# A change to a kernel

A Trainium2 kernel in raw Bass. Each change is traced through the code before it is run; then its result is given, and at the end why.

## The inputs

From the reference program:

~~~python
kernel_name = 'mk_adj_resnorm_d4_adj_r2_e2d566'
~~~

The reference program's inputs, by name, type and shape:

~~~text
x: float32 [4096, 128]
adj: float32 [4096, 4096]
L0_gnn_W_in: float32 [128, 128]
L0_gnn_W_out: float32 [128, 128]
L1_gnn_t: float32 [1]
L1_gnn_alpha: float32 [1]
L1_gnn_W: float32 [128, 128]
L1_gnn_b: float32 [128]
L2_gnn_W0: float32 [3, 128, 128]
L2_gnn_b0: float32 [128]
L2_gnn_W1: float32 [3, 128, 128]
L2_gnn_b1: float32 [128]
L3_gnn_beta1: float32 [1]
L3_gnn_beta2: float32 [1]
~~~

## The kernel

This version passes the check below. Parts that the changes do not touch are left out, as marked.

~~~python
import concourse.bass as bass
from concourse import mybir
from contextlib import ExitStack
def build_gnn_stack(nc, x, adj, w_in, w_out, alpha, w1t, b1, w2a, b2a, w2b, b2b, beta1, beta2, out):
    fp32 = mybir.dt.float32
    fp32r = mybir.dt.float32r
    ALU = mybir.AluOpType
    ACT = mybir.ActivationFunctionType
    AX = mybir.AxisListType
    P = 128
    N, D = x.shape
    NT = N // P
    Q = 32
    NA = P // Q
    RANGE = N // NA
    CH = 512
    NCH = N // CH
    TPC = CH // P
    GR = CH // Q
    NU = 8
    QC = RANGE // NU
    SETS = QC // Q
    TILE = SETS * CH
    ORDER = (0, 2, 1, 4, 3, 6, 5, 7)
    LR = 4
    SR = 4
    HR = 2
    WR = 2
    FR = 4
    OC = N // 2
    OT = 2
    NO = NT // OT
    EPS = 1e-5
    NEG = -1e9
    LEAK = 0.3
    NORM_MIN2 = 1e-24
    KINDS = ["in", "l1", "cheb1", "cheb2", "cheb1", "cheb2f"]
    RES_PASSES = [1, 5]
    AGG_DVE = [1, 3, 5]
    X_PASSES = [0, 1, 3, 5]
    LN_PASSES = [0, 1, 5]
    ELU_PASSES = [3, 5]
    FOLD_PASSES = [0, 1, 2, 3, 4]
    def nth(passes, p, k):
        return NCH * passes.index(p) + k
    ctx = ExitStack()
    with ctx:
        def sb(name, shape, dt=fp32):
            return ctx.enter_context(nc.sbuf_tensor(name, shape, dt))
        def sem(name):
            return ctx.enter_context(nc.semaphore(name))
# ... lines 52 to 60 left out
        with nc.sbuf_tensor("ring", [P, FR, N], fp32) as ring:
# ... lines 62 to 65 left out
        with ExitStack() as passes_ctx:
            def sb_a(name, shape, dt=fp32):
                return passes_ctx.enter_context(nc.sbuf_tensor(name, shape, dt))
            xt = sb_a("xt", [P, N])
            t1t = sb_a("t1t", [P, N])
            with nc.sbuf_tensor("tring", [P, SR, SETS, CH], fp32) as tring:
                pass
            low_ring = sb_a("low_ring", [P, SR, SETS, CH], fp32r)
            with nc.sbuf_tensor("x_first", [P, 2, NT, D], fp32) as x_first:
# ... lines 75 to 119 left out
        x1_d = nc.dram_tensor("x1_d", [N, D], fp32, kind="Internal").ap()
        x2_d = nc.dram_tensor("x2_d", [N, D], fp32, kind="Internal").ap()
        x3_d = nc.dram_tensor("x3_d", [N, D], fp32, kind="Internal").ap()
        h_d = nc.dram_tensor("h_d", [N, D], fp32, kind="Internal").ap()
        hk_d = nc.dram_tensor("hk_d", [P, N], fp32, kind="Internal").ap()
        psum = ctx.enter_context(nc.psum_tensor("psum", [P, 8, CH], fp32))
# ... lines 126 to 133 left out
        def split_tile(u):
            return tring[:, u // 2 % SR]
        def low_tile(u):
            return low_ring[:, u // 2 % SR]
        def high_tile(u):
            return high_ring[:, u // 2 % HR]
        def whole_tile(u):
            return whole_ring[:, u // 2 % WR]
        loaded = [sem(f"loaded{i}") for i in range(FR)]
# ... lines 143 to 155 left out
        high_made = sem("high_made")
        low_made = sem("low_made")
        mm_done = sem("mm_done")
        x_high = sem("x_high")
        x_split = sem("x_split")
        x_whole = sem("x_whole")
        xr_in = [sem("xr_in0"), sem("xr_in1")]
        xr_used = sem("xr_used")
        ys_high = sem("ys_high")
        ys_low = sem("ys_low")
        x_stored = sem("x_stored")
        agg_act = sem("agg_act")
        agg_dve = sem("agg_dve")
        y_ready = sem("y_ready")
        y_used = sem("y_used")
        post = sem("post")
# ... lines 172 to 174 left out
        rstd_ready = sem("rstd_ready")
        ss_ready = sem("ss_ready")
        rn_ready = sem("rn_ready")
        ys_ready = sem("ys_ready")
        ns_ready = sem("ns_ready")
        xn_copied = sem("xn_copied")
        folded = sem("folded")
        folded_whole = sem("folded_whole")
        x_ready = sem("x_ready")
        xt_done = sem("xt_done")
        s_ready = sem("s_ready")
        s_masked = sem("s_masked")
        a_loaded = [[sem(f"a_loaded{i}_{q}") for q in range(4)] for i in range(FR)]
        masked = sem("masked")
# ... lines 189 to 221 left out
        def pairs(eng, body):
            body(0, 0)
            body(1, 1)
            with eng.Fori(1, NCH // 2) as m:
                body(m * 2, 0)
                body(m * 2 + 1, 1)
        def before(passes, p, k):
            whole = NCH * len([q for q in passes if q < p])
            return whole + k if p in passes else whole
        def wait_apart(eng, semaphore, value):
            eng.wait_ge(semaphore, value)
            eng.sem_inc(carried, 1)
        def wait_some(eng, semaphore, value):
            if not (isinstance(value, int) and value <= 0):
                eng.wait_ge(semaphore, value)
        def attention(eng, step):
            for tt in range(4):
                step(0, tt, True, tt >= 2, False)
            with eng.Fori(1, NT // 4 - 1) as g:
                for tt in range(4):
                    step(g, tt, True, True, True)
            for tt in range(4):
                step(NT // 4 - 1, tt, True, True, True)
            for tt in range(4):
                step(NT // 4, tt, False, tt < 2, True)
        def next_tile(g, tt):
            return (g, tt + 1) if tt < 3 else (g + 1, 0)
        def pt_cut(w, tt):
            return (slice(None), slice(4 * w, 4 * w + 4), slice(tt % 2 * P, (tt % 2 + 1) * P))
        def row(ap):
            return ap.rearrange("p a d -> p (a d)")
        class Steps:
            def __init__(self, eng, semaphore, base):
                self.eng, self.semaphore, self.base, self.n = eng, semaphore, base, 0
            def inc(self, instruction):
                instruction.then_inc(self.semaphore, 1)
                self.n += 1
            def wait(self):
                self.eng.wait_ge(self.semaphore, self.base + self.n)
        block = ctx.enter_context(nc.Block())
        @block.sync
        def _(sp):
# ... lines 264 to 274 left out
            for p in range(6):
                with sp.Fori(0, NCH // 2) as m:
                    for kk in range(2):
                        for i in range(NU):
                            wait_apart(sp, transposed, m * (2 * NU) + (NU * (NCH * p + kk) + i + 1))
                            for a in range(NA):
                                c0 = RANGE * a + QC * ORDER[i]
                                src = adj[bass.ds(m * (2 * CH) + kk * CH, CH), c0:c0 + QC]
                                dst = load_ring[Q * a:Q * (a + 1), i % LR, :].rearrange("p (g c) -> p g c", c=QC)
                                sp.dma_start(dst, src.rearrange("(g q) c -> q g c", q=Q))\
                                  .then_inc(loaded[i % LR], 16)
                        if p in RES_PASSES:
                            sp.wait_ge(x_stored, 16 * NCH * (RES_PASSES.index(p) + 1))
                            wait_apart(sp, xr_used, m * 2 + (nth(RES_PASSES, p, kk) + 1))
                            x_d = x1_d if p == 1 else x2_d
                            sp.dma_start(xr[:, kk], x_d[bass.ds(m * (2 * CH) + kk * CH, CH), :]
                                         .rearrange("(t p) d -> p t d", p=P)).then_inc(xr_in[kk], 16)
            sp.wait_ge(mm_done, NU * NCH * 6 + NU)
            for layer in range(2):
                if layer == 1:
# ... lines 295 to 306 left out
        N_CONSTS = 11
        LOADS_O = 2 * NO // FR * 16
        @block.tensor
        def _(pe):
# ... lines 311 to 316 left out
            pe.wait_ge(consts, 16 * N_CONSTS)
            pe.wait_ge(x_in, 16 * (1 + NA))
            pe.wait_ge(ident_ready, 4)
            with pe.Fori(0, 2) as sweep:
# ... lines 321 to 331 left out
                for t in range(NT // 2):
                    nc.tensor.matmul(psum[:, t // TPC, t % TPC * D:(t % TPC + 1) * D],
                                     out_s[:, t * P:(t + 1) * P], w_out_s[:, :], start=True, stop=True)
                for t in range(NT // 2):
                    last = nc.tensor.matmul(psum[:, 4, t:t + 1], col_s[:, t * P:(t + 1) * P], ones[:, :],
                                            start=True, stop=True)
                last.then_inc(o_mm, 1)
            pe.wait_ge(o_res, 3)
            pe.wait_ge(x_split, 4)
            pe.wait_ge(x_whole, 16 * 4 * NA)
            for p in range(6):
                kind = KINDS[p]
                if p > 0:
                    pe.wait_ge(folded, 16 * NA * NCH * p)
                    pe.wait_ge(folded_whole, 16 * NA * NCH * p)
                def multiply(k, parity, u):
                    kk, t = divmod(u, TPC)
                    if u % 2 == 0:
                        pe.wait_ge(low_made, k * (NU // 2) + (NU // 2 * NCH * p + u // 2 + 1))
                        high, low = high_tile(u), low_tile(u)
                    else:
                        pe.wait_ge(transposed, k * NU + (NU * NCH * p + ORDER.index(u) + 1 + LR))
                        whole = whole_tile(u)
                    for s in range(SETS):
                        start, stop = u + s == 0, (u == NU - 1 and s == SETS - 1)
                        if u % 2 == 0:
                            x_high_part, x_low_part = (xp[:, p % 2, kk, s, t // 2, i, :] for i in range(2))
                            nc.tensor.matmul(psum[:, parity, :], x_high_part, high[:, s, :], start=start, stop=stop)
                            nc.tensor.matmul(psum[:, parity, :], x_high_part, low[:, s, :], start=False, stop=stop)
                            last = nc.tensor.matmul(psum[:, parity, :], x_low_part, high[:, s, :],
                                                    start=False, stop=stop)
                        else:
                            last = nc.tensor.matmul(psum[:, parity, :], xw[:, p % 2, kk, s, t // 2, :],
                                                    whole[:, s, :], start=start, stop=stop)
                    last.then_inc(mm_done, 1)
                def rows(k):
                    pe.wait_ge(agg_act, NCH * p + k + 1)
                    if p in AGG_DVE:
                        pe.wait_ge(agg_dve, nth(AGG_DVE, p, 0) + k + 1)
                    pe.wait_ge(y_used, NCH * p + k + 1)
                    for t in range(TPC):
                        o = psum[:, 2, t * D:(t + 1) * D]
                        cut = slice(t * P, (t + 1) * P)
                        if kind == "in":
                            last = nc.tensor.matmul(o, agg_s[:, cut], w_in_s[:, :], start=True, stop=True)
                        elif kind == "l1":
                            last = nc.tensor.matmul(o, agg_s[:, cut], w1_s[:, :], start=True, stop=True)
                        elif kind == "cheb1":
                            last = nc.tensor.transpose(o, agg_s[:, cut], ident[:, :])
                        else:
                            w = w2_s[:, (p - 3) // 2]
                            nc.tensor.matmul(o, st0[:, cut], w[:, 0, :], start=True, stop=False)
                            nc.tensor.matmul(o, st1[:, cut], w[:, 1, :], start=False, stop=False)
                            last = nc.tensor.matmul(o, agg_s[:, cut], w[:, 2, :], start=False, stop=True)
                    last.then_inc(y_ready, 1)
                def columns(k):
                    if p not in X_PASSES:
                        return
                    if p == 5:
                        pe.wait_ge(ns_ready, k + 1)
                    else:
                        pe.wait_ge(ys_ready, NCH * p + k + 1)
                    pe.wait_ge(xt_done, before(X_PASSES, p, k) + 1)
                    for t in range(TPC):
                        src = ns[:, t, :] if p == 5 else ys[:, t, :]
                        last = nc.tensor.transpose(psum[:, 3, t * P:(t + 1) * P], src, ident[:, :])
                    last.then_inc(x_ready, 1)
                def chunk(k, parity):
                    first = isinstance(k, int) and k == 0
                    for u in range(NU):
                        multiply(k, parity, u)
                        if u == 1 and not first:
                            rows(k - 1)
                    if not first:
                        columns(k - 1)
                pairs(pe, chunk)
                rows(NCH - 1)
                columns(NCH - 1)
            for layer in range(2):
                R0 = NT * layer
                G0 = NT // 2 * layer
                pe.wait_ge(k_split, 4 * (layer + 1))
                BLOCKS = ({0: 3, 2: 4, 4: 5, 6: 6, 7: 7}, {2: 0, 4: 1, 6: 2})
                def product(block):
                    for u in range(4 * block, 4 * block + 4):
                        for v, probs in ((v_h, pt_h), (v_h, pt_l), (v_l, pt_h)):
                            last = nc.tensor.matmul(psum[:, 6, 0:PT2], v[:, u, :], probs[:, u, :],
                                                    start=(u == 0 and v is v_h and probs is pt_h),
                                                    stop=(u == NT - 1 and v is v_l))
                    if block == 7:
                        last.then_inc(pv_done, 1)
                def step(g, tt, scores, back, ends):
                    if scores:
                        pe.wait_ge(ql_ready, g * 4 + (R0 + tt + 1))
                    for q in range(4):
# ... lines 427 to 440 left out
                        for w in (2 * q, 2 * q + 1):
# ... lines 442 to 455 left out
                            if ends and tt % 2 and w == 1:
                                G = g * 2 + (tt // 2 - 2)
# ... lines 458 to 473 left out
        SWEEP_STEPS = NO * OT + 4
        POST_STEPS = {"in": 2, "l1": 3, "cheb1": 0, "cheb2": 1, "cheb2f": 6}
        H_STEPS = (3, 6)
        @block.vector
        def _(ve):
# ... lines 479 to 484 left out
            ve.sem_inc(ev_low, 2)
            ve.wait_ge(x_in, 16 * (1 + NA))
            ve.wait_ge(consts, 16 * N_CONSTS)
            deg_c = psum[:, 4, 0:NT // 2]
# ... lines 489 to 547 left out
            def moments(steps, src, tiles):
                for t in range(tiles):
                    last = nc.vector.bn_stats(stats[:, t, :], src[:, t, :])
                steps.inc(last)
                wait_apart(ve, steps.semaphore, steps.base + steps.n)
                for t in range(tiles):
                    last = nc.vector.bn_aggr(mv[:, t, :], stats[:, t, :])
                steps.inc(last)
                steps.wait()
                nc.vector.tensor_scalar(var_s[:, 0:tiles], mv[:, 0:tiles, 1], EPS, None, ALU.add).then_inc(var_ready, 1)
            def transpose(p, k, i):
                u = ORDER[i]
                ve.wait_ge(loaded[i % LR], k * (32 * NA) + (LOADS_O + 16 * NA * (2 * NCH * p + i // LR + 1)))
                back = NU if u % 2 == 0 else 2 * WR
                ve.wait_ge(mm_done, k * NU + (NU * NCH * p + u + 1 - back + NU))
                dst = split_tile(u) if u % 2 == 0 else whole_tile(u)
                src = load_ring[:, i % LR, :].rearrange("p (g b q) -> p g b q", g=GR, q=Q)
                nc.vector.transpose(dst.rearrange("p b (g q) -> p g b q", q=Q), src).then_inc(transposed, 1)
            def pass_steps(p, post_base):
                kind = KINDS[p]
                def aggregate(k, parity):
                    if p not in AGG_DVE:
                        return
                    ve.wait_ge(xt_done, before(X_PASSES, p, 0) + 1)
                    cut = bass.ds(k * CH, CH)
                    if kind == "l1":
                        ve.wait_ge(agg_act, k + (NCH * p + 1))
                        ins = nc.vector.scalar_tensor_tensor(agg_s[:, :], xt[:, cut], om_a[:, :], agg_s[:, :],
                                                             ALU.mult, ALU.add)
                    else:
                        ve.wait_ge(mm_done, k * NU + (NU * (NCH * p + 2)))
                        ve.wait_ge(y_ready, k + (NCH * p + 1))
                        ins = nc.vector.scalar_tensor_tensor(agg_s[:, :], psum[:, parity, :], 2.0, xt[:, cut],
                                                             ALU.mult, ALU.subtract)
                    ins.then_inc(agg_dve, 1)
                def ys_free(k):
                    wait_some(ve, x_stored, before(LN_PASSES, p, k) * 16)
                    wait_some(ve, folded_whole, before(FOLD_PASSES, p, k) * (16 * NA))
                    if p == 5:
                        wait_some(ve, xn_copied, k)
                    wait_some(ve, folded, before(FOLD_PASSES, p, k) * (16 * NA))
                    wait_some(ve, x_ready, before(X_PASSES, p, k))
                def layernorm(k, p_index, src):
                    ve.wait_ge(rstd_ready, k + (p_index + 1))
                    for t in range(TPC):
                        last = nc.vector.tensor_scalar(ys[:, t, :], src[:, t, :], mv[:, t, 0:1],
                                                       rstd[:, t:t + 1], ALU.subtract, ALU.mult)
                    last.then_inc(ys_ready, 1)
                    high_part(k)
                def high_part(k):
                    if p in FOLD_PASSES:
                        ve.wait_ge(ys_ready, k + (NCH * p + 1))
                        nc.vector.tensor_copy(yp[:, :, 0, :], ys[:, 0:4:2, :]).then_inc(ys_high, 1)
                def residual(k, parity):
                    ve.wait_ge(xr_in[parity], k * 8 + (16 - 8 * parity + 8 * NCH * RES_PASSES.index(p)))
                def epilogue(k, parity, stage):
                    if stage == 0:
                        state[0] = Steps(ve, post, k * POST_STEPS[kind] + post_base)
                    steps = state[0]
                    seen = k + (NCH * p + 2)
                    if stage == 0:
# ... lines 609 to 618 left out
                        elif kind == "l1":
# ... lines 620 to 625 left out
                            ve.wait_ge(y_used, seen)
                            residual(k, parity)
                            steps.inc(nc.vector.scalar_tensor_tensor(rs[:, :, :], rs[:, :, :], 0.0,
                                                                     xr[:, parity], ALU.max, ALU.add))
                            steps.wait()
                            ve.sem_inc(xr_used, 1)
                            moments(steps, rs, TPC)
                        elif kind == "cheb1":
                            ys_free(k)
                            nc.vector.tensor_copy(ys[:, :, :].rearrange("p t d -> p (t d)"), psum[:, 2, :])\
                              .then_inc(ys_ready, 1)
                            high_part(k)
                            ve.sem_inc(y_used, 1)
                        else:
                            for t in range(TPC):
                                last = nc.vector.tensor_tensor(rs[:, t, :], psum[:, 2, t * D:(t + 1) * D],
                                                               b2_s[:, (p - 3) // 2, :], ALU.add)
                            last.then_inc(y_used, 1)
                            ve.wait_ge(y_used, seen)
                            if p == 5:
                                wait_some(ve, x_ready, before(X_PASSES, p, k))
                            nc.vector.tensor_scalar(ns[:, :, :], rs[:, :, :], 0.0, None, ALU.min).then_inc(elu_in, 1)
                            ve.wait_ge(elu_in, k + (before(ELU_PASSES, p, 0) + 1))
                            steps.inc(nc.vector.tensor_scalar(rs[:, :, :], rs[:, :, :], 0.0, None, ALU.max))
                    elif stage == 1:
                        if kind in ("in", "l1"):
                            ys_free(k)
                            layernorm(k, before(LN_PASSES, p, 0), rs)
                        elif kind == "cheb2":
                            ys_free(k)
                            steps.wait()
                            ve.wait_ge(elu_out, k + (before(ELU_PASSES, p, 0) + 1))
                            nc.vector.scalar_tensor_tensor(ys[:, :, :], ns[:, :, :], -1.0, rs[:, :, :],
                                                           ALU.add, ALU.add).then_inc(ys_ready, 1)
                            high_part(k)
                        elif kind == "cheb2f":
                            steps.wait()
                            ve.wait_ge(elu_out, k + (before(ELU_PASSES, p, 0) + 1))
                            steps.inc(nc.vector.scalar_tensor_tensor(rs[:, :, :], ns[:, :, :], -1.0, rs[:, :, :],
                                                                     ALU.add, ALU.add))
                            steps.wait()
                            residual(k, parity)
                            steps.inc(nc.vector.tensor_tensor(rs[:, :, :], rs[:, :, :], xr[:, parity], ALU.add))
                            steps.wait()
                            ve.sem_inc(xr_used, 1)
                            moments(steps, rs, TPC)
                    elif stage == 2 and kind == "cheb2f":
                        ys_free(k)
                        layernorm(k, before(LN_PASSES, p, 0), rs)
                        ve.wait_ge(ys_ready, k + (NCH * p + 1))
                        for t in range(TPC):
                            last = nc.vector.tensor_tensor_reduce(out=rs[:, t, :], in0=ys[:, t, :],
                                                                  in1=ys[:, t, :],
                                                                  scale=1.0, scalar=0.0, op0=ALU.mult, op1=ALU.add,
                                                                  accum_out=ss[:, t:t + 1])
                        steps.inc(last)
                        steps.wait()
                        nc.vector.tensor_scalar(ss[:, :], ss[:, :], NORM_MIN2, None, ALU.max).then_inc(ss_ready, 1)
                    elif stage == 3:
                        if kind == "cheb2f":
# ... lines 686 to 695 left out
            for p in range(6):
                last_aggregate, last_epilogue = aggregate, epilogue
                aggregate, epilogue = pass_steps(p, post_base)
                def chunk(k, parity):
                    for i in range(4):
                        transpose(p, k, i)
                    if isinstance(k, int) and k == 0:
                        if p > 0:
                            last_aggregate(NCH - 1, 1)
                            for stage in range(4):
                                last_epilogue(NCH - 1, 1, stage)
                        for i in range(4, NU):
                            transpose(p, k, i)
                        return
                    aggregate(k - 1, 1 - parity)
                    for i in range(4, NU - 1):
                        transpose(p, k, i)
                    epilogue(k - 1, 1 - parity, 0)
                    epilogue(k - 1, 1 - parity, 1)
                    transpose(p, k, NU - 1)
                    epilogue(k - 1, 1 - parity, 2)
                    epilogue(k - 1, 1 - parity, 3)
# ... lines 718 to 726 left out
            for layer in range(2):
                R0 = NT * layer
                G0 = NT // 2 * layer
                def mask(g, tt, q):
                    ve.wait_ge(a_loaded[tt][q], g * 16 + 16 * (NT // 4 * layer + 1))
                    part = ring[:, tt, q * 2 * CH:(q + 1) * 2 * CH]
                    nc.vector.tensor_scalar(part, part, 0.0, NEG, ALU.is_le, ALU.mult).then_inc(masked, 1)
                def query_low(g, tt):
                    ve.wait_ge(qh_ready, g * 4 + (R0 + tt + 1))
                    nc.vector.tensor_tensor(q_l[:, tt % 2, :], q_f[:, 1, :], q_h[:, tt % 2, :].bitcast(fp32),
                                            ALU.subtract).then_inc(ql_ready, 1)
                def values_low(part):
                    ve.wait_ge(v_high, 2 * layer + part + 1)
                    half = slice(part * (NT // 2), (part + 1) * (NT // 2))
                    nc.vector.tensor_tensor(v_l[:, half, :], xn[:, half, :], v_h[:, half, :].bitcast(fp32),
                                            ALU.subtract).then_inc(v_split, 1)
                def finish_rows(g, tt):
                    G = g * 2 + (tt // 2 - 2)
# ... lines 745 to 778 left out
                def finish_norm(g, tt):
                    G = g * 2 + (tt // 2 - 2)
# ... lines 781 to 837 left out
        def _(act):
# ... lines 839 to 855 left out
            act.dma_start(sc[:, 2:3], beta2.partition_broadcast(P)).then_inc(consts, 16)
            act.wait_ge(x_in, 16 * (1 + NA))
            for kk in range(2):
                for t in (0, 2):
# ... lines 860 to 878 left out
            act.wait_ge(consts, 16 * N_CONSTS)
            def high_part(p, k, u):
                act.wait_ge(transposed, k * NU + (NU * NCH * p + ORDER.index(u) + 1 + LR))
                act.wait_ge(mm_done, k * NU + (NU * NCH * p + u + 1 - 2 * HR + NU))
                nc.scalar.activation(high_tile(u), split_tile(u), ACT.Copy).then_inc(high_made, 1)
            def pass_steps(p):
                kind = KINDS[p]
                def stage(k, parity):
                    cut = bass.ds(k * CH, CH)
                    act.wait_ge(y_ready, k + (NCH * p + 1))
                    if kind in ("cheb2", "cheb2f"):
                        act.wait_ge(xt_done, before(X_PASSES, p, 0) + 1)
                        nc.scalar.activation(st0[:, :], xt[:, cut], ACT.Copy)
                        act.wait_ge(agg_act, NCH * p)
                        nc.scalar.activation(st1[:, :], t1t[:, cut], ACT.Copy).then_inc(agg_act, 1)
                        return
                    act.wait_ge(mm_done, k * NU + (NU * (NCH * p + 2)))
                    if kind == "l1":
                        nc.scalar.activation(agg_s[:, :], psum[:, parity, :], ACT.Identity, scale=sc[:, 0:1])\
                          .then_inc(agg_act, 1)
                    elif kind == "in":
                        nc.scalar.activation(agg_s[:, :], psum[:, parity, :], ACT.Copy).then_inc(agg_act, 1)
                    else:
                        wait_some(act, agg_act, NCH * p)
                        nc.scalar.activation(t1t[:, cut], psum[:, parity, :], ACT.Copy)
                        nc.scalar.activation(agg_s[:, :], psum[:, parity, :], ACT.Copy).then_inc(agg_act, 1)
                def elu(k):
                    if p in ELU_PASSES:
                        act.wait_ge(elu_in, k + (before(ELU_PASSES, p, 0) + 1))
                        nc.scalar.activation(ns[:, :, :], ns[:, :, :], ACT.Exp).then_inc(elu_out, 1)
                def columns(k):
                    if p in X_PASSES:
                        wait_apart(act, x_ready, k + (before(X_PASSES, p, 0) + 1))
                        nc.scalar.activation(xt[:, bass.ds(k * CH, CH)], psum[:, 3, :], ACT.Copy).then_inc(xt_done, 1)
                def rows_out(k):
                    act.wait_ge(ys_ready, NCH * p + k + 1)
                    if p in LN_PASSES:
                        x_d = (x1_d, x2_d, x3_d)[LN_PASSES.index(p)]
                        rows = x_d[k * CH:(k + 1) * CH, :].rearrange("(t p) d -> p t d", p=P)
                        act.dma_start(rows, ys[:, :, :]).then_inc(x_stored, 16)
                    if p in FOLD_PASSES:
                        m, kk = divmod(k, 2)
                        for s in range(NA):
                            act.dma_start(xw[Q * m:Q * (m + 1), (p + 1) % 2, kk, s], ys[Q * s:Q * (s + 1), 1:4:2, :])\
                              .then_inc(folded_whole, 16)
                return stage, elu, columns, rows_out
            stage, elu, columns, rows_out = None, None, None, None
            def last_chunk():
                columns(NCH - 2)
                stage(NCH - 1, 1)
                elu(NCH - 1)
                rows_out(NCH - 1)
                columns(NCH - 1)
            for p in range(6):
                def chunk(k, parity):
                    first = isinstance(k, int) and k == 0
                    high_part(p, k, 0)
                    high_part(p, k, 2)
                    if first:
                        if p > 0:
                            last_chunk()
                    else:
                        if not (isinstance(k, int) and k == 1):
                            columns(k - 2)
                        stage(k - 1, 1 - parity)
                    high_part(p, k, 4)
                    if not first:
                        elu(k - 1)
                    high_part(p, k, 6)
                    if not first:
                        rows_out(k - 1)
                chunk(0, 0)
                stage, elu, columns, rows_out = pass_steps(p)
                for k in range(1, NCH):
                    chunk(k, k % 2)
            last_chunk()
            act.wait_ge(xt_done, 4 * NCH + 1)
            act.wait_ge(xn_copied, NCH)
            for layer in range(2):
                R0 = NT * layer
                G0 = NT // 2 * layer
                if layer == 1:
# ... lines 961 to 964 left out
                def query_high(g, tt):
                    act.wait_ge(q_made, g * 4 + (R0 + tt + 1))
                    nc.scalar.activation(q_h[:, tt % 2, :], q_f[:, 1, :], ACT.Copy).then_inc(qh_ready, 1)
                def step(g, tt, scores, back, ends):
                    more = scores and not (isinstance(g, int) and g * 4 + tt == NT - 1)
                    exp = (scores or tt == 0) and not (isinstance(g, int) and g * 4 + tt == 0)
                    G = g * 2 + (tt // 2 - 2)
# ... lines 972 to 1006 left out
        def _(pool):
            nc.gpsimd.memset(ones[:, :], 1.0).then_inc(ident_ready, 1)
            nc.gpsimd.memset(mhalf[:, :], -0.5).then_inc(ident_ready, 1)
            nc.gpsimd.memset(ident[:, :], 0.0).then_inc(ident_ready, 1)
            pool.wait_ge(ident_ready, 3)
            nc.gpsimd.affine_select(out=ident[:, :], in_=ident[:, :], compare_op=ALU.not_equal, fill=1.0,
# ... lines 1013 to 1015 left out
            for kk in range(2):
                for t in (1, 3):
                    b0 = (kk * TPC + t) * NA
                    for a in range(NA):
                        rows = x[RANGE * a + Q * b0:RANGE * a + Q * (b0 + NA), :]
                        pool.dma_start(xw[Q * a:Q * (a + 1), 0, kk, :, t // 2, :],
                                       rows.rearrange("(s q) d -> q s d", q=Q)).then_inc(x_whole, 16)
            pool.wait_ge(x_in, 16 * (1 + NA))
            for kk in range(2):
                for t in (0, 2):
                    b0 = (kk * TPC + t) * NA
                    pool.wait_ge(x_high, 2 * kk + t // 2 + 1)
                    nc.gpsimd.tensor_tensor(xp[:, 0, kk, :, t // 2, 1, :], x_folded[:, b0:b0 + NA, :],
                                            xp[:, 0, kk, :, t // 2, 0, :].bitcast(fp32), ALU.subtract)\
                      .then_inc(x_split, 1)
            def low_part(p, k, u):
                pool.wait_ge(high_made, NU // 2 * (NCH * p + k) + u // 2 + 1)
                nc.gpsimd.tensor_tensor(low_tile(u), split_tile(u), high_tile(u).bitcast(fp32), ALU.subtract)\
                  .then_inc(low_made, 1)
            def variance(p, k):
                if p in LN_PASSES:
                    pool.wait_ge(var_ready, nth(LN_PASSES, p, k) + 1)
                    nc.gpsimd.tensor_tensor(rstd[:, :], var_s[:, :], mhalf[:, :], ALU.pow).then_inc(rstd_ready, 1)
            def fold(p, k):
                m, kk = divmod(k, 2)
                if p in FOLD_PASSES:
                    pool.wait_ge(ys_high, nth(FOLD_PASSES, p, k) + 1)
                    nc.gpsimd.tensor_tensor(yp[:, :, 1, :], ys[:, 0:4:2, :], yp[:, :, 0, :].bitcast(fp32), ALU.subtract)\
                      .then_inc(ys_low, 1)
                    pool.wait_ge(ys_low, nth(FOLD_PASSES, p, k) + 1)
                    for s in range(NA):
                        pool.dma_start(xp[Q * m:Q * (m + 1), (p + 1) % 2, kk, s], yp[Q * s:Q * (s + 1)])\
                          .then_inc(folded, 16)
                if p == 5:
                    pool.wait_ge(ys_ready, NCH * p + k + 1)
                    nc.gpsimd.tensor_copy(xn[:, k * TPC:(k + 1) * TPC, :], ys[:, :, :]).then_inc(xn_copied, 1)
                    pool.wait_ge(ss_ready, k + 1)
                    nc.gpsimd.tensor_tensor(rn[:, :], ss[:, :], mhalf[:, :], ALU.pow).then_inc(rn_ready, 1)
            for p in range(6):
                for k in range(NCH):
                    low_part(p, k, 0)
                    low_part(p, k, 2)
                    if k > 0:
                        low_part(p, k, 4)
                        variance(p, k - 1)
                        low_part(p, k, 6)
                        fold(p, k - 1)
                    else:
                        if p > 0:
                            variance(p - 1, NCH - 1)
                            fold(p - 1, NCH - 1)
                        low_part(p, k, 4)
                        low_part(p, k, 6)
            variance(5, NCH - 1)
            fold(5, NCH - 1)
            pool.wait_ge(x_stored, 16 * 3 * NCH)
            for layer in range(2):
                R0 = NT * layer
                def query(g, tt):
                    if not (layer == 0 and isinstance(g, int) and g * 4 + tt == 0):
                        pool.wait_ge(ql_ready, g * 4 + (R0 + tt))
                    cut = bass.ds(g * (4 * P) + tt * P, P)
                    nc.gpsimd.tensor_tensor(q_f[:, 0, :], k_h[:, cut].bitcast(fp32), k_l[:, cut].bitcast(fp32),
                                            ALU.add).then_inc(q_raw, 1)
                    wait_apart(pool, q_raw, g * 4 + (R0 + tt + 1))
                    nc.gpsimd.tensor_scalar(q_f[:, 1, :], q_f[:, 0, :], sc[:, 1 + layer:2 + layer], None, ALU.mult)\
                      .then_inc(q_made, 1)
                def x3_rows(G):
                    return bass.ds(G * PT2, PT2)
                def step(g, tt, scores, back, ends):
                    G = g * 2 + (tt // 2 - 2)
                    if scores and not (isinstance(g, int) and g * 4 + tt == NT - 1):
                        query(*next_tile(g, tt))
                    if ends and tt % 2 and layer == 0:
# ... lines 1090 to 1092 left out
                        pool.wait_ge(hss_ready, G + 1)
                        nc.gpsimd.tensor_tensor(rn[:, 0:2], ss[:, 0:2], mhalf[:, 0:2], ALU.pow).then_inc(hrn_ready, 1)
                        wait_apart(pool, hk_ready, G + 2)
                        pool.dma_start(hk_d[:, x3_rows(G)], hk[:, :]).then_inc(hk_stored, 16)
# ... lines 1097 to 1121 left out
_INS = ["x", "adj", "L0_gnn_W_in", "L0_gnn_W_out", "L1_gnn_alpha", "L1_gnn_W", "L1_gnn_b",
        "L2_gnn_W0", "L2_gnn_b0", "L2_gnn_W1", "L2_gnn_b1", "L3_gnn_beta1", "L3_gnn_beta2"]
def kernel(**inputs):
# ... lines 1125 to 1130 left out
    for name in _INS:
# ... lines 1132 to 1136 left out
        args.append(nc.dram_tensor(f"in_{name}_dram", a.shape, mybir.dt.from_np(a.dtype),
                                   kind="ExternalInput").ap())
    out = nc.dram_tensor("out_dram", (4096, 128), mybir.dt.float32, kind="ExternalOutput").ap()
# ... lines 1140 to 1143 left out
~~~

## The check

Each version is built for the chip and then run in the instruction-level simulator with its race detector on. The run must end, and the outputs must be finite and agree with the reference within bounds. A version can fail by a data race, a semaphore race, a deadlock, NaN or inf, wrong values, a read of memory that it has not written, or a refusal by the build. The simulator fills memory that was never written with NaN and refuses most reads of bytes that still belong to an earlier tile.

## Change 1, to the kernel above

~~~diff
--- before.py
+++ after.py
@@ -162,7 +162,7 @@
         xr_in = [sem("xr_in0"), sem("xr_in1")]
         xr_used = sem("xr_used")
         ys_high = sem("ys_high")
-        ys_low = sem("ys_low")
+        ys_split = sem("ys_split")
         x_stored = sem("x_stored")
         agg_act = sem("agg_act")
         agg_dve = sem("agg_dve")
@@ -178,8 +178,8 @@
         ys_ready = sem("ys_ready")
         ns_ready = sem("ns_ready")
         xn_copied = sem("xn_copied")
-        folded = sem("folded")
-        folded_whole = sem("folded_whole")
+        folded = [sem("folded_even"), sem("folded_odd")]
+        folded_whole = [sem("whole_even"), sem("whole_odd")]
         x_ready = sem("x_ready")
         xt_done = sem("xt_done")
         s_ready = sem("s_ready")
@@ -339,31 +339,28 @@
             pe.wait_ge(o_res, 3)
             pe.wait_ge(x_split, 4)
             pe.wait_ge(x_whole, 16 * 4 * NA)
-            for p in range(6):
+            def multiply(p, k, parity, u):
+                kk, t = divmod(u, TPC)
+                if u % 2 == 0:
+                    pe.wait_ge(low_made, k * (NU // 2) + (NU // 2 * NCH * p + u // 2 + 1))
+                    high, low = high_tile(u), low_tile(u)
+                else:
+                    pe.wait_ge(transposed, k * NU + (NU * NCH * p + ORDER.index(u) + 1 + LR))
+                    whole = whole_tile(u)
+                for s in range(SETS):
+                    start, stop = u + s == 0, (u == NU - 1 and s == SETS - 1)
+                    if u % 2 == 0:
+                        x_high_part, x_low_part = (xp[:, p % 2, kk, s, t // 2, i, :] for i in range(2))
+                        nc.tensor.matmul(psum[:, parity, :], x_high_part, high[:, s, :], start=start, stop=stop)
+                        nc.tensor.matmul(psum[:, parity, :], x_high_part, low[:, s, :], start=False, stop=stop)
+                        last = nc.tensor.matmul(psum[:, parity, :], x_low_part, high[:, s, :],
+                                                start=False, stop=stop)
+                    else:
+                        last = nc.tensor.matmul(psum[:, parity, :], xw[:, p % 2, kk, s, t // 2, :],
+                                                whole[:, s, :], start=start, stop=stop)
+                last.then_inc(mm_done, 1)
+            def pass_steps(p):
                 kind = KINDS[p]
-                if p > 0:
-                    pe.wait_ge(folded, 16 * NA * NCH * p)
-                    pe.wait_ge(folded_whole, 16 * NA * NCH * p)
-                def multiply(k, parity, u):
-                    kk, t = divmod(u, TPC)
-                    if u % 2 == 0:
-                        pe.wait_ge(low_made, k * (NU // 2) + (NU // 2 * NCH * p + u // 2 + 1))
-                        high, low = high_tile(u), low_tile(u)
-                    else:
-                        pe.wait_ge(transposed, k * NU + (NU * NCH * p + ORDER.index(u) + 1 + LR))
-                        whole = whole_tile(u)
-                    for s in range(SETS):
-                        start, stop = u + s == 0, (u == NU - 1 and s == SETS - 1)
-                        if u % 2 == 0:
-                            x_high_part, x_low_part = (xp[:, p % 2, kk, s, t // 2, i, :] for i in range(2))
-                            nc.tensor.matmul(psum[:, parity, :], x_high_part, high[:, s, :], start=start, stop=stop)
-                            nc.tensor.matmul(psum[:, parity, :], x_high_part, low[:, s, :], start=False, stop=stop)
-                            last = nc.tensor.matmul(psum[:, parity, :], x_low_part, high[:, s, :],
-                                                    start=False, stop=stop)
-                        else:
-                            last = nc.tensor.matmul(psum[:, parity, :], xw[:, p % 2, kk, s, t // 2, :],
-                                                    whole[:, s, :], start=start, stop=stop)
-                    last.then_inc(mm_done, 1)
                 def rows(k):
                     pe.wait_ge(agg_act, NCH * p + k + 1)
                     if p in AGG_DVE:
@@ -396,17 +393,29 @@
                         src = ns[:, t, :] if p == 5 else ys[:, t, :]
                         last = nc.tensor.transpose(psum[:, 3, t * P:(t + 1) * P], src, ident[:, :])
                     last.then_inc(x_ready, 1)
+                return rows, columns
+            rows, columns = None, None
+            for p in range(6):
+                last_rows, last_columns = rows, columns
+                rows, columns = pass_steps(p)
                 def chunk(k, parity):
                     first = isinstance(k, int) and k == 0
                     for u in range(NU):
-                        multiply(k, parity, u)
+                        if first and p > 0 and u % TPC == 0:
+                            pe.wait_ge(folded[u // TPC], NA * 16 * (NCH // 2) * p)
+                            pe.wait_ge(folded_whole[u // TPC], NA * 16 * (NCH // 2) * p)
+                        multiply(p, k, parity, u)
                         if u == 1 and not first:
                             rows(k - 1)
+                        if u == 1 and first and p > 0:
+                            last_rows(NCH - 1)
+                        if u == TPC - 1 and first and p > 0:
+                            last_columns(NCH - 1)
                     if not first:
                         columns(k - 1)
                 pairs(pe, chunk)
-                rows(NCH - 1)
-                columns(NCH - 1)
+            rows(NCH - 1)
+            columns(NCH - 1)
             for layer in range(2):
                 R0 = NT * layer
                 G0 = NT // 2 * layer
@@ -580,12 +589,17 @@
                         ins = nc.vector.scalar_tensor_tensor(agg_s[:, :], psum[:, parity, :], 2.0, xt[:, cut],
                                                              ALU.mult, ALU.subtract)
                     ins.then_inc(agg_dve, 1)
-                def ys_free(k):
+                def ys_free(k, parity):
                     wait_some(ve, x_stored, before(LN_PASSES, p, k) * 16)
-                    wait_some(ve, folded_whole, before(FOLD_PASSES, p, k) * (16 * NA))
                     if p == 5:
                         wait_some(ve, xn_copied, k)
-                    wait_some(ve, folded, before(FOLD_PASSES, p, k) * (16 * NA))
+                    if p in FOLD_PASSES:
+                        n = NA * 16 * (NCH // 2 * FOLD_PASSES.index(p) + parity)
+                        for done in (folded, folded_whole):
+                            wait_some(ve, done[1 - parity], (k - parity) * (NA * 8) + n)
+                    else:
+                        for done in (folded, folded_whole):
+                            ve.wait_ge(done[1], NA * 16 * (NCH // 2 * len(FOLD_PASSES)))
                     wait_some(ve, x_ready, before(X_PASSES, p, k))
                 def layernorm(k, p_index, src):
                     ve.wait_ge(rstd_ready, k + (p_index + 1))
@@ -593,11 +607,14 @@
                         last = nc.vector.tensor_scalar(ys[:, t, :], src[:, t, :], mv[:, t, 0:1],
                                                        rstd[:, t:t + 1], ALU.subtract, ALU.mult)
                     last.then_inc(ys_ready, 1)
-                    high_part(k)
-                def high_part(k):
+                    split(k)
+                def split(k):
                     if p in FOLD_PASSES:
                         ve.wait_ge(ys_ready, k + (NCH * p + 1))
                         nc.vector.tensor_copy(yp[:, :, 0, :], ys[:, 0:4:2, :]).then_inc(ys_high, 1)
+                        ve.wait_ge(ys_high, k + (nth(FOLD_PASSES, p, 0) + 1))
+                        nc.vector.tensor_tensor(yp[:, :, 1, :], ys[:, 0:4:2, :], yp[:, :, 0, :].bitcast(fp32),
+                                                ALU.subtract).then_inc(ys_split, 1)
                 def residual(k, parity):
                     ve.wait_ge(xr_in[parity], k * 8 + (16 - 8 * parity + 8 * NCH * RES_PASSES.index(p)))
                 def epilogue(k, parity, stage):
@@ -631,10 +648,10 @@
                             ve.sem_inc(xr_used, 1)
                             moments(steps, rs, TPC)
                         elif kind == "cheb1":
-                            ys_free(k)
+                            ys_free(k, parity)
                             nc.vector.tensor_copy(ys[:, :, :].rearrange("p t d -> p (t d)"), psum[:, 2, :])\
                               .then_inc(ys_ready, 1)
-                            high_part(k)
+                            split(k)
                             ve.sem_inc(y_used, 1)
                         else:
                             for t in range(TPC):
@@ -649,15 +666,15 @@
                             steps.inc(nc.vector.tensor_scalar(rs[:, :, :], rs[:, :, :], 0.0, None, ALU.max))
                     elif stage == 1:
                         if kind in ("in", "l1"):
-                            ys_free(k)
+                            ys_free(k, parity)
                             layernorm(k, before(LN_PASSES, p, 0), rs)
                         elif kind == "cheb2":
-                            ys_free(k)
+                            ys_free(k, parity)
                             steps.wait()
                             ve.wait_ge(elu_out, k + (before(ELU_PASSES, p, 0) + 1))
                             nc.vector.scalar_tensor_tensor(ys[:, :, :], ns[:, :, :], -1.0, rs[:, :, :],
                                                            ALU.add, ALU.add).then_inc(ys_ready, 1)
-                            high_part(k)
+                            split(k)
                         elif kind == "cheb2f":
                             steps.wait()
                             ve.wait_ge(elu_out, k + (before(ELU_PASSES, p, 0) + 1))
@@ -670,7 +687,7 @@
                             ve.sem_inc(xr_used, 1)
                             moments(steps, rs, TPC)
                     elif stage == 2 and kind == "cheb2f":
-                        ys_free(k)
+                        ys_free(k, parity)
                         layernorm(k, before(LN_PASSES, p, 0), rs)
                         ve.wait_ge(ys_ready, k + (NCH * p + 1))
                         for t in range(TPC):
@@ -920,38 +937,30 @@
                         m, kk = divmod(k, 2)
                         for s in range(NA):
                             act.dma_start(xw[Q * m:Q * (m + 1), (p + 1) % 2, kk, s], ys[Q * s:Q * (s + 1), 1:4:2, :])\
-                              .then_inc(folded_whole, 16)
+                              .then_inc(folded_whole[kk], 16)
                 return stage, elu, columns, rows_out
             stage, elu, columns, rows_out = None, None, None, None
-            def last_chunk():
-                columns(NCH - 2)
-                stage(NCH - 1, 1)
-                elu(NCH - 1)
-                rows_out(NCH - 1)
-                columns(NCH - 1)
             for p in range(6):
-                def chunk(k, parity):
-                    first = isinstance(k, int) and k == 0
+                for k in range(NCH):
                     high_part(p, k, 0)
                     high_part(p, k, 2)
-                    if first:
-                        if p > 0:
-                            last_chunk()
-                    else:
-                        if not (isinstance(k, int) and k == 1):
-                            columns(k - 2)
-                        stage(k - 1, 1 - parity)
+                    if p > 0 or k > 1:
+                        columns((k - 2) % NCH)
+                    if k == 1 or p == 0 and k == 0:
+                        stage, elu, columns, rows_out = pass_steps(p)
+                    if p > 0 or k > 0:
+                        stage((k - 1) % NCH, (k - 1) % 2)
                     high_part(p, k, 4)
-                    if not first:
-                        elu(k - 1)
+                    if p > 0 or k > 0:
+                        elu((k - 1) % NCH)
                     high_part(p, k, 6)
-                    if not first:
-                        rows_out(k - 1)
-                chunk(0, 0)
-                stage, elu, columns, rows_out = pass_steps(p)
-                for k in range(1, NCH):
-                    chunk(k, k % 2)
-            last_chunk()
+                    if p > 0 or k > 0:
+                        rows_out((k - 1) % NCH)
+            columns(NCH - 2)
+            stage(NCH - 1, 1)
+            elu(NCH - 1)
+            rows_out(NCH - 1)
+            columns(NCH - 1)
             act.wait_ge(xt_done, 4 * NCH + 1)
             act.wait_ge(xn_copied, NCH)
             for layer in range(2):
@@ -1039,13 +1048,10 @@
             def fold(p, k):
                 m, kk = divmod(k, 2)
                 if p in FOLD_PASSES:
-                    pool.wait_ge(ys_high, nth(FOLD_PASSES, p, k) + 1)
-                    nc.gpsimd.tensor_tensor(yp[:, :, 1, :], ys[:, 0:4:2, :], yp[:, :, 0, :].bitcast(fp32), ALU.subtract)\
-                      .then_inc(ys_low, 1)
-                    pool.wait_ge(ys_low, nth(FOLD_PASSES, p, k) + 1)
+                    pool.wait_ge(ys_split, nth(FOLD_PASSES, p, k) + 1)
                     for s in range(NA):
                         pool.dma_start(xp[Q * m:Q * (m + 1), (p + 1) % 2, kk, s], yp[Q * s:Q * (s + 1)])\
-                          .then_inc(folded, 16)
+                          .then_inc(folded[kk], 16)
                 if p == 5:
                     pool.wait_ge(ys_ready, NCH * p + k + 1)
                     nc.gpsimd.tensor_copy(xn[:, k * TPC:(k + 1) * TPC, :], ys[:, :, :]).then_inc(xn_copied, 1)
@@ -1055,17 +1061,16 @@
                 for k in range(NCH):
                     low_part(p, k, 0)
                     low_part(p, k, 2)
+                    low_part(p, k, 4)
                     if k > 0:
-                        low_part(p, k, 4)
                         variance(p, k - 1)
                         low_part(p, k, 6)
                         fold(p, k - 1)
-                    else:
-                        if p > 0:
-                            variance(p - 1, NCH - 1)
-                            fold(p - 1, NCH - 1)
-                        low_part(p, k, 4)
-                        low_part(p, k, 6)
+                        continue
+                    if p > 0:
+                        variance(p - 1, NCH - 1)
+                        fold(p - 1, NCH - 1)
+                    low_part(p, k, 6)
             variance(5, NCH - 1)
             fold(5, NCH - 1)
             pool.wait_ge(x_stored, 16 * 3 * NCH)
~~~

### Trace

1. The hunks in diff order.
 - Semaphores: `ys_low` becomes `ys_split`; `folded` and `folded_whole` become even/odd pairs.
 - Tensor: `multiply` takes `p`; `pass_steps(p)` returns `rows, columns`. The last chunk's rows and columns of pass p-1 move into chunk 0 of pass p, after u=1 and u=3 (banks 2, 3). Fold waits move to u=0 and u=4.
 - Vector: `ys_free(k, parity)` waits per parity; `split` also makes `yp[:, :, 1, :]`.
 - Scalar: `last_chunk` is dissolved; the loop uses `(k-2) % NCH` and `(k-1) % NCH`; `folded_whole[kk]`.
 - Pool: `fold` loses its subtract; `low_part(p, 0, 4)` comes before `variance(p-1, 7)`.

2. Numbers. N=4096, D=128: NCH=8, NT=32, NA=4, NU=8, SETS=4, TPC=4. `mm_done` has base 8 (`NU * NCH * 6 + NU` at the end), `transposed` base 4. `y_ready` and `xt_done` waits read as base 1, since at p=0 `stage(0)` waits for `y_ready` 1 before any rows and the tensor engine's `columns(0)` waits for `xt_done` 1. The lines setting some of these bases are left out, but the change does not touch them.

3. Are the operands of u=0..3 complete at `pe.wait_ge(folded[0], NA * 16 * (NCH // 2) * p)`? Each even chunk adds 4·16=64, four a pass, so 256p is all even chunks of passes before p. `kk, t = divmod(u, TPC)` gives kk=0 for u=0..3, and `fold` writes `xp[Q*m:..., (p+1)%2, kk, s]` with kk=k%2. Chunks 0,2,4,6 fill m=0..3, that is all 128 partitions of kk=0. The odd halves are waited for at u=4. `xw` matches. While the tensor engine reads kk=0, chunk 7's DMAs write kk=1, which is disjoint along the free dimension.

4. Can pass p's folds overwrite `xp[(p+1)%2]` still read by pass p-1? The first needs rows(0) of pass p, issued after every pass p-1 multiply; the Trainium skill (tensor engine) says matmuls start and complete in program order. Covered.

5. PSUM. Chunk 0 of pass p writes bank 0, whose last reader is the aggregation of chunk 6 (`stage(6)` or DVE `aggregate(6)`); rows(6), run in chunk 7, waited for `agg_act` and, where used, `agg_dve`. Chunk 7's bank 1 is read by `stage(7)` or DVE `last_aggregate(7, 1)`; chunk 1 overwrites it only after `last_rows(7)`, which waits for both. Banks 2 and 3 get start=True products in the middle of bank 0's group. Does that clear bank 0's bits? The Trainium skill's PSUM page limits the clear to the bank written, so bank 0 keeps its sum.

6. Deadlock at the boundary, tensor engine first. Multiply u=0 needs chunk 6's fold: Pool ran `fold(p-1, 6)` in k=7, and ACT ran `rows_out(6)` there. Multiply u=1 needs transposes through i=2; DVE runs i=0..3 (u=0,2,1,4) before `last_aggregate`. Their `mm_done` targets are prior u=0, prior u=2, prior u=5, prior u=4. All are met by chunk 7. Then rows(7) needs `agg_act`: ACT does high 0 (prior u=4), high 2 (prior u=6), columns(6) (tensor end of chunk 7), stage(7) (chunk 7 done, rows(6)). It is reachable.

7. ACT now places `high_part(p, 0, 4)` before `elu(7)`. It waits for transpose i=3 and multiply u=0 of pass p, neither of which needs elu. Pool's `low_part(p,0,4)` before `variance(p-1,7)` needs that high part only. So `rstd_ready` arrives and DVE finishes the last epilogue; its `elu_out` wait in cheb2 comes from the elu after high 4. No cycle there.

8. Multiply u=3 needs transpose i=4, issued by DVE after the last epilogue; that epilogue needs rows(7), already issued after u=1. The i=4 transpose waits for u=0 of the current chunk's whole-ring history (u-4, prior u=7). Columns(7) after u=3 needs `ys_ready`, given, and `xt_done` for columns(6), given by ACT at k=0. At u=4: `folded[1]` needs Pool's `fold(p-1,7)`, after `ys_split`; `folded_whole[1]` needs `rows_out(7)` after high 6. High 6 needs i=5 and multiply u=2. Nothing there waits for u=4. Pool's low 6 follows the fold, and u=6 follows u=4. The ring advances.

9. ACT columns(7) of pass p-1 now run at k=1 of pass p, after high 0 and high 2 of chunk 1, which need multiplies u=4 and u=6 of chunk 0. At p=1 DVE `aggregate(0)` waits for `xt_done` 9, after only the first four transposes of chunk 1, whose `mm_done` targets and source loads do not need it. SP has loaded chunk 1's first pieces unless it is stopped at `x_stored` 128, which `rows_out(7)` at k=0 gives. Chunk 0 can finish without chunk 1's loads. The wait is met.

10. Closure binding on ACT: at k=0, p>0 the old `columns(6)`, `stage(7,1)`, `elu(7)`, `rows_out(7)` run; at k=1 `columns(7)` runs before `pass_steps(p)` replaces it, then `stage(0,0)`. At p=0, k=0 the functions are created and nothing runs. The tail does 6, then 7. Each chunk occurs once. On the tensor engine `last_rows` carries p-1, and the final calls carry 5.

11. `ys_free`. k=1, parity 1, index 0: `folded[0] >= 0+64`, chunk 0 landed. k=2: `folded[1] >= 64`, chunk 1. k=7: `folded[0] >= 192+64=256`, chunk 6. k=0, index 1: `folded[1] >= 256`, chunk 7 of pass 0. For p=5: 1280, all five passes' odd chunks; even ones were waited for before each odd write. Can two chunks' increments on one parity overlap? Chunk k+1 waits for chunk k before `ys_split` of k+1, so chunk k+2's DMAs follow full arrival. The skill's DMA page warns about shared completion semaphores; here no count is mixed.

12. `split`. The copy writes `yp[...,0,:]`, then `ve.wait_ge(ys_high, k + (nth(FOLD_PASSES, p, 0) + 1))` completes it before the subtract reads it; the Vector page demands such a wait on the same engine. Both inputs are SBUF, full partitions, shape [128,2,128], legal for VectorE. The old `yp` readers are the fold DMAs and the previous chunk's subtract, covered by `ys_free`. Pool's DMA waits for `ys_split`, after both halves. The next `ys` write waits for `folded`, hence after the subtract. In cheb1 `ve.sem_inc(y_used, 1)` still follows a wait on `ys_ready`, so bank 2 has been read.

13. Left-out lines (parts of epilogue, the vector tail) might name altered helpers; the printed lines show no such use. Two net semaphores are added; the full total is not printed.

14. Correction to step 8: transpose i=4 (u=3) targets count u-3=0 beyond the chunk base, that is prior u=7, already finished; the conclusion stands. The riskiest access is the early read of `xp`/`xw` kk=0 while chunk 7 is still folding, closed by `pe.wait_ge(folded[u // TPC], ...)` and its twin. No fault remains, so a pass is forecast.

Verdict before the run: it passes the check (chance of passing: 86 in 100).

### Result

The version passed the check.

## Why change 1 passed

A near version was refused by the build:

~~~text
ValueError: only gpsimd can initiate dmas that cast (dtypes that differ, or float32r to float32r), but attempted to cast in_=AP(tensor=SBTensorHandle(name='yp', shape=VecI64([128, 2, 2, 128]), dtype=dt.float32r, base_partition=0, manual_sbuf_range=None, manual_base_name=None, donated_from=None), offset=0, ap=[[512, 32], [256, 2], [128, 2], [1, 128]], const_val=None, runtime_checks=(), dep_tracking_offset=None) to out=AP(tensor=SBTensorHandle(name='xp', shape=VecI64([128, 2, 2, 4, 2, 2, 128]), dtype=dt.float32r, base_partition=0, manual_sbuf_range=None, manual_base_name=None, donated_from=None), offset=4096, ap=[[8192, 32], [256, 2], [128, 2], [1, 128]], const_val=None, runtime_checks=(), dep [cut]
~~~

From that version to this one (the hunks that bear on the fault; 4 others are left out):

~~~diff
--- before.py
+++ after.py
@@ -934,9 +938,5 @@
                         for s in range(NA):
                             act.dma_start(xw[Q * m:Q * (m + 1), (p + 1) % 2, kk, s], ys[Q * s:Q * (s + 1), 1:4:2, :])\
-                              .then_inc(folded[kk], 16)
-                        act.wait_ge(ys_split, nth(FOLD_PASSES, p, k) + 1)
-                        for s in range(NA):
-                            act.dma_start(xp[Q * m:Q * (m + 1), (p + 1) % 2, kk, s], yp[Q * s:Q * (s + 1)])\
-                              .then_inc(folded[kk], 16)
+                              .then_inc(folded_whole[kk], 16)
                 return stage, elu, columns, rows_out
             stage, elu, columns, rows_out = None, None, None, None
@@ -1046,5 +1046,11 @@
                     pool.wait_ge(var_ready, nth(LN_PASSES, p, k) + 1)
                     nc.gpsimd.tensor_tensor(rstd[:, :], var_s[:, :], mhalf[:, :], ALU.pow).then_inc(rstd_ready, 1)
-            def rows_in_place(p, k):
+            def fold(p, k):
+                m, kk = divmod(k, 2)
+                if p in FOLD_PASSES:
+                    pool.wait_ge(ys_split, nth(FOLD_PASSES, p, k) + 1)
+                    for s in range(NA):
+                        pool.dma_start(xp[Q * m:Q * (m + 1), (p + 1) % 2, kk, s], yp[Q * s:Q * (s + 1)])\
+                          .then_inc(folded[kk], 16)
                 if p == 5:
                     pool.wait_ge(ys_ready, NCH * p + k + 1)
~~~

The place where the change could most easily break is which queue issues the fold of the split rows. `split` now makes both halves of `yp` on the Vector engine, so the copy into `xp` no longer has to follow a Pool instruction. The near version issued it from the Scalar queue in `rows_out`: `act.dma_start(xp[...], yp[Q * s:Q * (s + 1)])`. The build refused it: "only gpsimd can initiate dmas that cast (dtypes that differ, or float32r to float32r)". The message names `yp` and `xp`, both float32r. Offset 4096 is the other half of `xp`, so with p = 0 this is the first fold.

The passing version keeps `pool.dma_start(xp[...], yp[...])` in `fold`, after `pool.wait_ge(ys_split, ...)`. Of the fold's copies Scalar keeps only the one into `xw` from `ys`. That copy built, so it does not cast; its declarations are left out.

The rule comes from the message. The Trainium skill's DMA page agrees: a float32r source is read as float32, so a float32r destination always casts, and casts belong to GpSimd.

The order is kept by `folded[kk]` and `folded_whole[kk]`, each fed by one queue: 64 per chunk, 256 per parity and pass. What a chip would do with the refused copy is not run.

The trace in hindsight. The forecast was right. Steps 3 and 11 decided it; recounted, 64, 256p, 256 and 1280 hold.

Step 8 is false in "waits for u=0 of the current chunk's whole-ring history": for u=3 the target is 3+1-4 = 0 beyond the chunk base, so prior u=7. Step 14 corrects it.

Step 5 is false in "Banks 2 and 3 get start=True products": bank 3 gets only `nc.tensor.transpose`, and so does bank 2 in cheb1. They are still other banks than bank 0.

Step 12 checked the subtract's operands but never asked which queue may issue the float32r fold, which is what the build refused in the near version. Steps 6 to 9 rested on a partly left-out `epilogue`. The pass settles step 13's semaphore total for the build.

To carry over. When a change moves a DMA to another issuing queue, check the dtypes at both ends: a float32r to float32r copy counts as a cast and must be issued from GpSimd.
